# A change to a kernel

A Trainium2 kernel in raw Bass for eight cores. Each change is traced through the code before it is run; then its result is given, and at the end why.

## The inputs

From the reference program:

~~~python
kernel_name = 'mk_adaln_d1_jaxref_r4_36fe0e'
_drawn_inputs = setup_inputs
def setup_inputs(seed: int=0):
    np.random.seed(seed)
    _w = jnp.asarray
    def _L0_attn_setup():
        import jax, jax.numpy as jnp
        import numpy as np
        B, S, H_DIM = (2, 512, 512)
        N_HEADS, D_HEAD = (16, 128)
        key = jax.random.key(seed)
        k1, k2, k3 = jax.random.split(key, 3)
        x = jax.random.normal(k1, (B, S, H_DIM), dtype=jnp.float32)
        w_qkv = jax.random.normal(k2, (H_DIM, 3 * N_HEADS * D_HEAD), dtype=jnp.float32) * 0.02
        w_o = jax.random.normal(k3, (N_HEADS * D_HEAD, H_DIM), dtype=jnp.float32) * 0.02
        return {'x': x, 'w_qkv': w_qkv, 'w_o': w_o}
    _L0_attn_in = _L0_attn_setup()
    def _L0_ffn_setup():
        import jax, jax.numpy as jnp
        import numpy as np
        DIM = 512
        HID = 1408
        ZERO_POINT = 128.0
        def _qlinear(x, wq, scale):
            W = (wq.astype(jnp.float32) - ZERO_POINT) * scale[:, None]
            return jnp.einsum('bsd,hd->bsh', x, W)
        key = jax.random.key(seed)
        ks = jax.random.split(key, 7)
        B, S = (4, 512)
        sg = jax.random.uniform(ks[1], (HID,)) * (0.02 / np.sqrt(DIM)) + 0.0001
        su = jax.random.uniform(ks[3], (HID,)) * (0.02 / np.sqrt(DIM)) + 0.0001
        sd = jax.random.uniform(ks[5], (DIM,)) * (0.02 / np.sqrt(HID)) + 0.0001
        return {'x': jax.random.normal(ks[0], (B, S, DIM), dtype=jnp.float32), 'wq_gate': jax.random.randint(ks[2], (HID, DIM), 0, 64, dtype=jnp.int32), 's_gate': sg, 'wq_up': jax.random.randint(ks[4], (HID, DIM), 0, 64, dtype=jnp.int32), 's_up': su, 'wq_down': jax.random.randint(ks[6], (DIM, HID), 0, 64, dtype=jnp.int32), 's_down': sd}
    _L0_ffn_in = _L0_ffn_setup()
    _L0_c = _w((lambda *s: np.random.randn(*s).astype(np.float32) * 0.05)(8, 512))
    _L0_wmod = _w((lambda *s: np.random.randn(*s).astype(np.float32) * 0.05)(512, 6 * 512) * 512 ** (-0.5))
    _d = {'L0_attn_x': _L0_attn_in['x'], 'L0_attn_w_qkv': _L0_attn_in['w_qkv'], 'L0_attn_w_o': _L0_attn_in['w_o'], 'L0_ffn_wq_gate': _L0_ffn_in['wq_gate'], 'L0_ffn_s_gate': _L0_ffn_in['s_gate'], 'L0_ffn_wq_up': _L0_ffn_in['wq_up'], 'L0_ffn_s_up': _L0_ffn_in['s_up'], 'L0_ffn_wq_down': _L0_ffn_in['wq_down'], 'L0_ffn_s_down': _L0_ffn_in['s_down'], 'L0_c': _L0_c, 'L0_wmod': _L0_wmod}
    _x0 = _d['L0_attn_x']
    _d['L0_attn_x'] = jax.random.normal(jax.random.fold_in(jax.random.key(seed), 1), (8, 512, 512), dtype=_x0.dtype)
    del _x0
    return _d
def setup_inputs(seed=0):
    import zlib
    import numpy as np
    out = dict(_drawn_inputs(seed))
    spreads = {}
    factors = {'L0_ffn_s_gate': 8.0, 'L0_ffn_s_up': 8.0, 'L0_ffn_s_down': 8.0}
    for name, (base, spread) in spreads.items():
        noise = np.random.default_rng([zlib.crc32(name.encode()), seed]).standard_normal(out[name].shape)
        drawn = base * np.exp(spread * noise) if base else spread * noise
        out[name] = jnp.asarray(drawn.astype(out[name].dtype))
    for name, factor in factors.items():
        out[name] = (out[name] * factor).astype(out[name].dtype)
    return out
~~~

## The kernel

This version passes the check below. Parts that the changes do not touch are left out, as marked.

~~~python
import concourse.bass as bass
from concourse import mybir
from contextlib import ExitStack
B, S, D = 8, 512, 512
HEADS, DH = 16, 128
HID = 1408
P = 128
KT = D // P
ST = S // P
HT = HID // P
HALF = S // 2
GROUP = 4
SLOTS = 2 * GROUP
LAST = HEADS - 1
RAW = 4
SPARE = 2
WO_RAW = 3
ZERO_POINT = 128.0
EPS = 1e-5
NARROW = 2.0 ** 24
SCALE = float(DH) ** -0.5
RSQRT_SEED = float(0x5F1FFFF9)
RSQRT_A, RSQRT_B = 0.703952253, 2.38924456
HALLEY = 0.375 * RSQRT_A
WARM_UP = 44
SPREAD = 96
HI, LO = 0, 1
SHIFT, SCALE1 = 0, 1
DVE_COLS = (1, 2, 3)
ROW_GA, ROW_SB, ROW_CB, ROW_GB = range(4)
GATE_A, GATE_B = 0, 1
BANK_K, BANK_QV, BANK_E, BANK_SUM = 4, 5, 6, 7
BANK_WIDE = 4
BANK_PART = 4
AHEAD = 4
PIECES = [(t, slice(0, D)) for t in range(ST - 1)] + [(ST - 1, slice(0, D // 2)), (ST - 1, slice(D // 2, D))]
POOL_ADDS, DVE_ADDS = (0, 3), (1, 2, 4)
SP_STORES, ACT_STORES = (0, 2, 4), (1, 3)
WO_IN_UNIT = {2: [0, 1], 3: [2, 3], **{u: [u] for u in range(4, LAST - 1)}, LAST - 1: [LAST - 1, LAST]}
PART_UNIT = {ROW_GA: -1, ROW_SB: 5, ROW_CB: 7, ROW_GB: 9}
PART_OF = {u: r for r, u in PART_UNIT.items()}
PROJECTED = LAST - 1 - GROUP
FOLD_FROM = 1
F = P // 2
FIRST_CHECK = 4
FIRST_LOAD = 2
CHECKED = [HT - 1 - c for c in range(HT)]
def adaln_block(nc, x, wqkv, wo, wffn, scale_gate, scale_up, scale_down, c, wmod_cols, wmod_rows, out):
    f32, f32r, i32 = mybir.dt.float32, mybir.dt.float32r, mybir.dt.int32
    ALU, ACT, AX = mybir.AluOpType, mybir.ActivationFunctionType, mybir.AxisListType
    ctx = ExitStack()
    with ctx:
        def sb(name, shape, dt):
            return ctx.enter_context(nc.sbuf_tensor(name, shape, dt))
        def sem(name):
            return ctx.enter_context(nc.semaphore(name))
        def as_f32(ap):
            return ap.bitcast(f32)
# ... lines 59 to 80 left out
        ones = sb("ones", [P, 1], f32)
# ... lines 82 to 84 left out
        cS = sb("cS", [P, KT], f32)
# ... lines 86 to 107 left out
        part, gate_sign = silu[:, 0, :], silu[:, 1, :]
        cols_part = {k: gate_sign[:, n * P:(n + 1) * P] for n, k in enumerate(DVE_COLS)}
        raw = w_int[:, :].rearrange("p (r n) -> p r n", r=RAW)
        spare = wqkv_raw[:, :, :, :, :].rearrange("p b a k n -> p b (a k n)").bitcast(i32)
        staged = as_f32(w_int[:, :])
        cols_in = staged[:, 0:2 * KT * D].rearrange("p (k j a m) -> p k j a m", k=KT, j=KT, a=2)
        row_in = [staged[:, 2 * KT * D:3 * KT * D].rearrange("p (j n) -> p j n", j=KT), hF, hF, hF]
        ps = [ctx.enter_context(nc.psum_tensor(f"bank{i}", [P, 512], f32)) for i in range(8)]
        upper = prob[0:F, 0, :]
        d_c, d_scale = sem("d_c"), sem("d_scale")
        d_x = [sem(f"d_x{t}") for t in range(ST)]
        d_cols = [sem(f"d_cols{k}") for k in range(KT)]
        d_row = [sem(f"d_row{r}") for r in range(4)]
        d_wqk = [sem(f"d_wqk{i}") for i in range(2)]
        d_wv = [sem(f"d_wv{i}") for i in range(2)]
        d_w0 = [sem(f"d_w0_{a}") for a in "qkv"]
        d_wo = [sem(f"d_wo{i}") for i in range(WO_RAW)]
        d_int = [sem(f"d_int{i}") for i in range(RAW)]
        d_spare = [sem(f"d_spare{i}") for i in range(SPARE)]
        d_out = [sem(f"d_out{n}") for n in range(len(PIECES))]
        s_const, s_ones, s_cs = sem("s_const"), sem("s_ones"), sem("s_cs")
        s_colpart, s_cols, s_mod1 = sem("s_colpart"), sem("s_cols"), sem("s_mod1")
        s_part, s_parthi, s_partlo, s_row, s_guard, s_rowdone = (sem("s_part"), sem("s_parthi"), sem("s_partlo"),
                                                                 sem("s_row"), sem("s_guard"), sem("s_rowdone"))
        s_chain, s_xn, s_shift, s_xn_act = sem("s_chain"), sem("s_xn"), sem("s_shift"), sem("s_xn_act")
        s_xT, s_hF, s_hhi = sem("s_xT"), sem("s_hF"), sem("s_hhi")
        s_hlo_dve, s_hlo_pool = sem("s_hlo_dve"), sem("s_hlo_pool")
        s_wqkhi, s_wqklo, s_wvhi, s_wvlo = sem("s_wqkhi"), sem("s_wqklo"), sem("s_wvhi"), sem("s_wvlo")
        s_w0hi = sem("s_w0hi")
        s_wogate, s_wohi, s_wolo = sem("s_wogate"), sem("s_wohi"), sem("s_wolo")
        s_q, s_k, s_v = sem("s_q"), sem("s_k"), sem("s_v")
        s_qhi, s_qlo, s_khi, s_klo = sem("s_qhi"), sem("s_qlo"), sem("s_khi"), sem("s_klo")
        s_score, s_max, s_prob, s_inv = sem("s_score"), sem("s_max"), sem("s_prob"), sem("s_inv")
        s_psum, s_sumhi, s_sumlo, s_sum = sem("s_psum"), sem("s_sumhi"), sem("s_sumlo"), sem("s_sum")
        s_upper, s_fold = sem("s_upper"), sem("s_fold")
        s_vraw, s_vsum, s_vhi, s_vlo = sem("s_vraw"), sem("s_vsum"), sem("s_vhi"), sem("s_vlo")
        s_e, s_acc, s_before = sem("s_e"), sem("s_acc"), sem("s_before")
        s_square, s_wide, s_widemm, s_wide_count = sem("s_square"), sem("s_wide"), sem("s_widemm"), sem("s_wide_count")
        s_guhi, s_gulo, s_dhi, s_dlo = sem("s_guhi"), sem("s_gulo"), sem("s_dhi"), sem("s_dlo")
        s_gate, s_up, s_silu, s_hid, s_hidhi, s_hidlo = (sem("s_gate"), sem("s_up"), sem("s_silu"), sem("s_hid"),
                                                         sem("s_hidhi"), sem("s_hidlo"))
        s_down, s_total, s_gated = sem("s_down"), sem("s_total"), sem("s_gated")
        s_fin_dve, s_fin_pool = sem("s_fin_dve"), sem("s_fin_pool")
# ... lines 151 to 153 left out
        DVE_LO = [(0, 1, 2, 3), (0, 3), (0, 2, 3)]
        POOL_LO = [[k for k in range(KT) if k not in ks] for ks in DVE_LO]
        def item(which, k):
            return KT * which + k
        def int_loads(tile):
            return sum(1 for t in CHECKED if t % RAW == tile % RAW)
        def ffn_raw(t):
            slot = t if t < RAW + SPARE else t - RAW - SPARE
            return raw[:, slot, :] if slot < RAW else spare[:, slot - RAW, :]
        def wait_ffn_raw(engine, t):
            if t < RAW:
                engine.wait_ge(d_int[t], 16 * int_loads(t))
            elif t < RAW + SPARE:
                engine.wait_ge(d_spare[t - RAW], 16)
            elif t < 2 * RAW + SPARE:
                engine.wait_ge(d_int[t - RAW - SPARE], 16 * (int_loads(t - RAW - SPARE) + 1))
            else:
                engine.wait_ge(d_spare[t - 2 * RAW - SPARE], 32)
        def store(engine, n):
            t, cols = PIECES[n]
            if n in POOL_ADDS:
                engine.wait_ge(s_fin_pool, POOL_ADDS.index(n) + 1)
            else:
                engine.wait_ge(s_fin_dve, DVE_ADDS.index(n) + 1)
            engine.dma_start(out_v[t, :, cols], res[:, t, cols]).then_inc(d_out[n], 16)
        def e_done(group):
            return ST * (group + 1)
        def ffn_weights(t, part_, p):
            if t % AHEAD < 2:
                return w_hl[:, t % AHEAD, p, part_ * D:(part_ + 1) * D]
            if t % AHEAD == 2:
                return (q_hl, k_hl, sum_hl)[part_][:, p, :]
            return wo_hl[:, part_, p, :]
        def probs(u, j):
            return prob[:, j, :] if u == LAST and j < 2 else ps[j][:, :]
        def folds(u):
            return FOLD_FROM <= u < LAST
        def bank_cols(k):
            return 6 + k % 2
        def bank_v(h):
            return BANK_QV if h else BANK_E
        def gate_bank(t):
            return 2 * (t - 2) if t in (2, 3) else 4 + t % 2
        def up_bank(t):
            return 2 * (t - 2) + 1 if t in (2, 3) else 6 + t % 2
        def banks_before(t):
            return t - 4 if t < 6 else t - 2
        def transposed(half, k):
            if half == 0:
                return ps[k // 2][:, k % 2 * HALF:(k % 2 + 1) * HALF]
            return ps[4 + k][:, HALF:S]
        @block.sync
        def _(sp):
            def load_w0(a):
                sp.dma_start(wqkv_raw[:, 0, a, :, :], wqkv[0, :, a, :, :]).then_inc(d_w0[a], 16)
            def load_wqk(h):
                if h >= 2:
                    sp.wait_ge(s_wqklo, 2 * (h - 1))
                sp.dma_start(wqkv_raw[:, h % 2, 0:2, :, :], wqkv[h, :, 0:2, :, :]).then_inc(d_wqk[h % 2], 16)
            def load_wv(h):
                if h >= 2:
                    sp.wait_ge(s_wvlo, h - 1)
                sp.dma_start(wqkv_raw[:, h % 2, 2, :, :], wqkv[h, :, 2, :, :]).then_inc(d_wv[h % 2], 16)
            def load_wo(h):
                sp.dma_start(wo_raw[:, h % WO_RAW, :], wo[h * DH:(h + 1) * DH, :]).then_inc(d_wo[h % WO_RAW], 16)
            def load_int(tile):
                sp.dma_start(raw[:, tile % RAW, :], wffn[tile, :, :]).then_inc(d_int[tile % RAW], 16)
            def load_row(r):
                sp.dma_start(row_in[r][:, :, :], wmod_rows[r, :, :, :]).then_inc(d_row[r], 16)
            for t in range(ST):
                sp.dma_start(res[:, t, :], x_v[t, :, :]).then_inc(d_x[t], 16)
            for k in range(KT):
                sp.dma_start(cols_in[:, k, :, :, :], wmod_cols[k, :, :, :, :]).then_inc(d_cols[k], 16)
                if k == 2:
                    load_w0(0)
# ... lines 229 to 242 left out
            for u in range(HEADS):
# ... lines 244 to 255 left out
                if n == 0:
                    sp.wait_ge(s_cols, KT)
                    sp.wait_ge(s_part, KT)
                if RAW <= n < HT:
# ... lines 260 to 281 left out
        def _(pool):
            pool.memset(ones[:, :], 1.0).then_inc(s_const, 1)
            pool.memset(neg_zero[:, :], -ZERO_POINT).then_inc(s_const, 1)
            pool.memset(shift_scale0[:, SHIFT:SHIFT + 1], 0.0).then_inc(s_const, 1)
            pool.memset(shift_scale0[:, SCALE1:SCALE1 + 1], 1.0).then_inc(s_const, 1)
            pool.memset(ident[:, :], 0.0).then_inc(s_const, 1)
            pool.wait_ge(s_const, 5)
            pool.affine_select(out=ident[:, :], in_=ident[:, :], compare_op=ALU.not_equal, fill=1.0, base=0,
                               pattern=[[-1, P]], channel_multiplier=1).then_inc(s_const, 1)
            def split_part(h, a):
                cols = slice(a * D, (a + 1) * D)
                return pool.tensor_tensor(w_hl[:, h % 2, LO, cols],
                                          wqkv_raw[:, h % 2, a, :, :].rearrange("p k n -> p (k n)"),
                                          as_f32(w_hl[:, h % 2, HI, cols]), ALU.subtract)
            def split_wqk(h, parts=(0, 1)):
                for a in parts:
                    pool.wait_ge(s_wqkhi, 2 * h - 1)
                    split_part(h, a).then_inc(s_wqklo, 1)
            def split_wv(h):
                pool.wait_ge(s_wvhi, h + 1)
                split_part(h, 2).then_inc(s_wvlo, 1)
            def gate_wo(h):
                pool.wait_ge(s_rowdone, 1)
                pool.wait_ge(d_wo[h % WO_RAW], 16 * (h // WO_RAW + 1))
                pool.tensor_tensor(wo_raw[:, h % WO_RAW, :], wo_raw[:, h % WO_RAW, :], gates[:, GATE_A, :], ALU.mult).then_inc(s_wogate, 1)
            def split_wo(h):
                pool.wait_ge(s_wohi, h + 1)
                pool.tensor_tensor(wo_hl[:, h % SLOTS, LO, :], wo_raw[:, h % WO_RAW, :], as_f32(wo_hl[:, h % SLOTS, HI, :]),
                                   ALU.subtract).then_inc(s_wolo, 1)
            def v_lo(u):
                pool.wait_ge(s_vhi, u + 1)
                pool.tensor_tensor(v_hl[:, u % SLOTS, LO, :], v_sum[:, :], as_f32(v_hl[:, u % SLOTS, HI, :]),
                                   ALU.subtract).then_inc(s_vlo, 1)
            def split_h(which, cols):
                for k in POOL_LO[which]:
                    pool.wait_ge(s_hhi, item(which, k) + 1)
                    pool.tensor_tensor(hT_hl[:, LO, k, cols], hF[:, k, cols], as_f32(hT_hl[:, HI, k, cols]),
                                       ALU.subtract).then_inc(s_hlo_pool, 1)
            for a in range(2):
                pool.wait_ge(d_w0[a], 16)
                pool.tensor_copy(w_hl[:, 0, HI, a * D:(a + 1) * D],
                                 wqkv_raw[:, 0, a, :, :].rearrange("p k n -> p (k n)")).then_inc(s_w0hi, 1)
                pool.wait_ge(s_w0hi, a + 1)
                split_part(0, a).then_inc(s_wqklo, 1)
            split_wv(0)
            split_wqk(1)
            for u in range(LAST):
                if u + 2 < HEADS:
                    split_wqk(u + 2)
                if u:
                    v_lo(u - 1)
                heads = WO_IN_UNIT.get(u, [])
                for h in heads:
                    gate_wo(h)
                if u + 1 < HEADS:
                    split_wv(u + 1)
                if not folds(u):
                    pool.wait_ge(s_sumhi, u + 1)
                    pool.tensor_tensor(sum_hl[:, LO, :], prob_sum[:, :], as_f32(sum_hl[:, HI, :]), ALU.subtract).then_inc(s_sumlo, 1)
                for h in heads:
                    split_wo(h)
# ... lines 343 to 345 left out
            for n in POOL_ADDS:
                t, cols = PIECES[n]
                pool.wait_ge(s_gated, n + 1)
                pool.tensor_tensor(res[:, t, cols], res[:, t, cols], down[:, t, cols], ALU.add).then_inc(s_fin_pool, 1)
        @block.scalar
        def _(act):
            act.dma_start(cT[:, :], c).then_inc(d_c, 16)
            act.preload_act_table(ACT.Silu)
            act.wait_ge(d_c, 16)
            act.activation(cS[:, :], cT[:, :], ACT.Silu).then_inc(s_cs, 1)
            act.preload_act_table(ACT.Exp)
            act.wait_ge(s_const, 6)
            act.activation(ones_r[:, :], ident[:, :], ACT.Copy, scale=0.0, bias=1.0).then_inc(s_ones, 1)
            def wv_hi0():
                act.wait_ge(d_w0[2], 16)
                act.activation(w_hl[:, 0, HI, 2 * D:3 * D], wqkv_raw[:, 0, 2, :, :].rearrange("p k n -> p (k n)"),
                               ACT.Copy).then_inc(s_wvhi, 1)
            def wqk_hi(h):
                act.wait_ge(d_wqk[h % 2], 16 * ((h + 1) // 2))
                if h >= 2:
                    act.wait_ge(s_k, h - 1)
                act.activation(w_hl[:, h % 2, HI, 0:2 * D],
                               wqkv_raw[:, h % 2, 0:2, :, :].rearrange("p a k n -> p (a k n)"), ACT.Copy).then_inc(s_wqkhi, 2)
            def wv_hi(h):
                act.wait_ge(d_wv[h % 2], 16 * ((h + 1) // 2))
                if h >= 2:
                    act.wait_ge(s_v, h - 1)
                act.activation(w_hl[:, h % 2, HI, 2 * D:3 * D],
                               wqkv_raw[:, h % 2, 2, :, :].rearrange("p k n -> p (k n)"), ACT.Copy).then_inc(s_wvhi, 1)
            def wo_hi(h):
                act.wait_ge(s_wogate, h + 1)
                if h >= SLOTS:
                    act.wait_ge(s_e, e_done(h // GROUP - 2))
                act.activation(wo_hl[:, h % SLOTS, HI, :], wo_raw[:, h % WO_RAW, :], ACT.Copy).then_inc(s_wohi, 1)
            def q_hi(h):
                act.wait_ge(s_q, h + 1)
                act.activation(q_hl[:, HI, :], ps[BANK_QV][:, :], ACT.Copy, scale=SCALE).then_inc(s_qhi, 1)
            def k_hi(h):
                act.wait_ge(s_k, h + 1)
                act.activation(k_hl[:, HI, :], ps[BANK_K][:, :], ACT.Copy).then_inc(s_khi, 1)
            def exps(u):
                if u:
                    act.wait_ge(s_psum, u)
                if u == LAST:
                    act.wait_ge(s_fold, LAST - FOLD_FROM)
                for j in range(ST):
                    act.wait_ge(s_max, ST * u + j + 1)
                    act.activation(probs(u, j), ps[j][:, :], ACT.Exp, bias=neg_max[:, j:j + 1],
                                   accum_out=row_sum[:, j:j + 1]).then_inc(s_prob, 1)
            def upper_half(u):
                act.wait_ge(s_psum, u + 1)
                if u > FOLD_FROM:
                    act.wait_ge(s_fold, u - FOLD_FROM)
                act.activation(upper, ps[ST - 1][F:P, :], ACT.Copy).then_inc(s_upper, 1)
            def sum_hi(u):
                if u:
                    act.wait_ge(s_sum, u)
                if folds(u):
                    act.wait_ge(s_fold, u - FOLD_FROM + 1)
                    act.activation(sum_hl[0:F, HI, :], ps[ST - 1][0:F, :], ACT.Copy).then_inc(s_sumhi, 1)
                else:
                    act.wait_ge(s_psum, u + 1)
                    act.activation(sum_hl[:, HI, :], prob_sum[:, :], ACT.Copy).then_inc(s_sumhi, 1)
            def v_copy(u):
                act.wait_ge(s_v, u + 1)
                if u:
                    act.wait_ge(s_vsum, u)
                act.activation(v_raw[:, :], ps[bank_v(u)][:, :], ACT.Copy).then_inc(s_vraw, 1)
            def v_hi(u):
                act.wait_ge(s_vsum, u + 1)
                if u >= SLOTS:
                    act.wait_ge(s_e, e_done(u // GROUP - 2))
                act.activation(v_hl[:, u % SLOTS, HI, :], v_sum[:, :], ACT.Copy).then_inc(s_vhi, 1)
            def part_hi(n):
                act.wait_ge(s_part, KT * ((ROW_GA, ROW_GB)[n] + 1))
                act.activation(part_hl[:, HI, :], part, ACT.Copy).then_inc(s_parthi, 1)
            def square(n):
                tile = CHECKED[n]
                loads = sum(1 for t in CHECKED[:n + 1] if t % RAW == tile % RAW)
                act.wait_ge(d_int[tile % RAW], 16 * loads)
                keep = tile < RAW
                if keep:
                    act.wait_ge(s_part, 4 * KT)
                act.activation(squared if keep else as_f32(raw[:, tile % RAW, :]), raw[:, tile % RAW, :], ACT.Square,
                               bias=neg_zero[:, :], accum_out=squares[:, n:n + 1]).then_inc(s_square, 1)
            def modulate(k, cols, in_, shift, scale):
                act.activation(hF[:, k, cols], in_, ACT.Identity, scale=scale, bias=shift).then_inc(s_hF, 1)
            def modulate_half(half):
                cols = slice(half * HALF, (half + 1) * HALF)
                for k in range(KT):
                    act.wait_ge(s_xT, KT + 2 * half + k // 2 + 1)
                    modulate(k, cols, transposed(half, k), mod2[:, SHIFT, k:k + 1], mod2[:, SCALE1, k:k + 1])
            def gate_up_weights(t):
# ... lines 439 to 454 left out
            def down_weights(t):
                if t >= AHEAD:
                    act.wait_ge(s_down, t - AHEAD + 1)
                elif t == 2:
                    act.wait_ge(s_sum, HEADS)
                act.activation(ffn_weights(t, 2, HI), ffn_raw(t)[:, 2 * D:3 * D], ACT.Copy,
                               bias=-ZERO_POINT).then_inc(s_dhi, 1)
# ... lines 462 to 464 left out
            for k in range(KT):
                act.wait_ge(s_xT, k + 1)
                act.wait_ge(s_mod1, k + 1)
                act.activation(ps[k][:, :], ps[k][:, :], ACT.Identity, scale=mod1[:, k, SCALE1:SCALE1 + 1],
                               bias=mod1[:, k, SHIFT:SHIFT + 1]).then_inc(s_hF, 1)
# ... lines 470 to 530 left out
        def _(dve):
            chain = [0]
            def steps_done():
                dve.wait_ge(s_chain, chain[0])
            def count(ins):
                ins.then_inc(s_chain, 1)
                chain[0] += 1
            def link(ins):
                count(ins)
                steps_done()
            def ln_stats(t):
                count(dve.bn_stats(bn[:, t, :], res[:, t, :]))
# ... lines 543 to 558 left out
            def normalise(t):
                dve.tensor_scalar(xn[:, t, :], res[:, t, :], mv[:, t, 0:1], rstd[:, t:t + 1],
                                  ALU.subtract, ALU.mult).then_inc(s_xn, 1)
            def h_hi(which, cols, k):
                dve.wait_ge(s_hF, item(which, k) + 1)
                dve.tensor_copy(hT_hl[:, HI, k, cols], hF[:, k, cols]).then_inc(s_hhi, 1)
            def h_lo(which, cols, k):
                dve.wait_ge(s_hhi, item(which, k) + 1)
                dve.tensor_tensor(hT_hl[:, LO, k, cols], hF[:, k, cols], as_f32(hT_hl[:, HI, k, cols]),
                                  ALU.subtract).then_inc(s_hlo_dve, 1)
            def split_h(which, cols):
                for pair in ((0, 1), (2, 3)):
                    for k in pair:
                        h_hi(which, cols, k)
                    for k in pair:
                        if k in DVE_LO[which]:
                            h_lo(which, cols, k)
            def maxima(u):
                for j in range(ST):
                    dve.wait_ge(s_score, ST * u + j + 1)
                    dve.tensor_reduce(neg_max[:, j:j + 1], ps[j][:, :], AX.X, ALU.max, negate=True).then_inc(s_max, 1)
            def sum_probs(u, between=None):
                dve.wait_ge(s_prob, ST * u + ST)
# ... lines 582 to 596 left out
            def sum_last():
# ... lines 598 to 600 left out
                dve.wait_ge(s_inv, ST * LAST + 1)
                dve.tensor_scalar(ps[2][:, :], ps[2][:, :], inv_sum[:, 2:3], None, ALU.mult).then_inc(s_inv, 1)
                dve.wait_ge(s_inv, ST * LAST + 2)
                dve.scalar_tensor_tensor(prob_sum[:, :], prob[:, 0, :], inv_sum[:, 0:1], ps[2][:, :],
                                         ALU.mult, ALU.add).then_inc(s_inv, 1)
                dve.wait_ge(s_inv, ST * LAST + 3)
                dve.scalar_tensor_tensor(ps[3][:, :], ps[3][:, :], inv_sum[:, 3:4], prob_sum[:, :],
                                         ALU.mult, ALU.add).then_inc(s_inv, 1)
                dve.wait_ge(s_inv, ST * LAST + 4)
                dve.scalar_tensor_tensor(prob_sum[:, :], prob[:, 1, :], inv_sum[:, 1:2], ps[3][:, :],
                                         ALU.mult, ALU.add).then_inc(s_psum, 1)
            def fold(u):
                dve.wait_ge(s_upper, u - FOLD_FROM + 1)
                dve.tensor_tensor(ps[ST - 1][0:F, :], ps[ST - 1][0:F, :], upper, ALU.add).then_inc(s_fold, 1)
            def sum_lo(u):
                dve.wait_ge(s_sumhi, u + 1)
                dve.tensor_tensor(sum_hl[F:P, HI, :], ps[ST - 1][0:F, :], as_f32(sum_hl[0:F, HI, :]),
                                  ALU.subtract).then_inc(s_sumlo, 1)
            def q_lo(h):
                dve.wait_ge(s_qhi, h + 1)
                dve.scalar_tensor_tensor(q_hl[:, LO, :], ps[BANK_QV][:, :], SCALE, as_f32(q_hl[:, HI, :]),
                                         ALU.mult, ALU.subtract).then_inc(s_qlo, 1)
            def k_lo(h):
                dve.wait_ge(s_khi, h + 1)
                dve.tensor_tensor(k_hl[:, LO, :], ps[BANK_K][:, :], as_f32(k_hl[:, HI, :]), ALU.subtract).then_inc(s_klo, 1)
            def scale_v(u):
                dve.wait_ge(s_vraw, u + 1)
                dve.wait_ge(s_sum, u + 1)
                if u:
                    dve.wait_ge(s_vlo, u)
                dve.tensor_tensor(v_sum[:, :], v_raw[:, :], ps[BANK_SUM][:, :], ALU.mult).then_inc(s_vsum, 1)
            def accumulate(n, t, bank):
                dve.wait_ge(s_e, n + 1)
                dve.tensor_tensor(res[:, t, :], ps[bank][:, :], res[:, t, :], ALU.add).then_inc(s_acc, 1)
            def row_part(r, blocks=range(KT)):
                dve.wait_ge(d_row[r], 16)
                if r:
                    dve.wait_ge(s_row, r)
                total = part if r else ps[BANK_SUM][:, :]
                if 0 in blocks:
                    dve.tensor_scalar(total, row_in[r][:, 0, :], cS[:, 0:1], None, ALU.mult).then_inc(s_part, 1)
                for j in blocks:
                    if j == 0:
                        continue
                    dve.wait_ge(s_part, KT * r + j)
                    dve.scalar_tensor_tensor(total if j < KT - 1 else part, row_in[r][:, j, :], cS[:, j:j + 1], total,
                                             ALU.mult, ALU.add).then_inc(s_part, 1)
            def part_lo(n):
                dve.wait_ge(s_parthi, n + 1)
                dve.tensor_tensor(part_hl[:, LO, :], part, as_f32(part_hl[:, HI, :]), ALU.subtract).then_inc(s_partlo, 1)
            def row_finish(r):
                dve.wait_ge(s_row, r + 1)
                if r in (ROW_SB, ROW_CB):
                    kind = SHIFT if r == ROW_SB else SCALE1
                    dve.tensor_scalar(mod2[:, kind, :], ps[BANK_SUM][:, 0:KT], float(kind == SCALE1), None, ALU.add).then_inc(s_rowdone, 1)
                    return
                n = (ROW_GA, ROW_GB).index(r)
# ... lines 658 to 660 left out
                dve.wait_ge(s_guard, steps + 1)
                dve.scalar_tensor_tensor(gate, ps[BANK_SUM][:, :], 4.0, gate_sign, ALU.mult, ALU.mult).then_inc(s_guard, 1)
                dve.wait_ge(s_guard, steps + 2)
                if r == ROW_GB:
                    gate_end(n).then_inc(s_guard, 1)
                    dve.wait_ge(s_guard, steps + 3)
                    dve.wait_ge(d_scale, 48)
                    dve.tensor_tensor(gate, gate, sd_row[:, :], ALU.mult).then_inc(s_rowdone, 1)
            def gate_end(n):
                gate = gates[:, n, :]
                return dve.scalar_tensor_tensor(gate, gate, 0.5, gate_sign, ALU.max, ALU.mult)
            def gate_a_end():
                dve.wait_ge(s_guard, 2)
                gate_end(GATE_A).then_inc(s_rowdone, 1)
                dve.sem_inc(s_guard, 2)
            def col_part(k, between=None):
                n = DVE_COLS.index(k)
                dve.wait_ge(d_cols[k], 16)
                dve.wait_ge(s_cs, 1)
                total = ps[BANK_PART][:, n * P:(n + 1) * P]
                cols = lambda j: cols_in[:, k, j, SCALE1, :]
                dve.tensor_scalar(total, cols(0), cS[:, 0:1], None, ALU.mult).then_inc(s_colpart, 1)
                if between:
                    between()
                for j in range(1, KT):
                    dve.wait_ge(s_colpart, KT * n + j)
                    dve.scalar_tensor_tensor(total if j < KT - 1 else cols_part[k], cols(j), cS[:, j:j + 1], total,
                                             ALU.mult, ALU.add).then_inc(s_colpart, 1)
            def mod1_cols(k):
                dve.wait_ge(s_cols, k + 1)
                dve.tensor_tensor(mod1[:, k, :], ps[bank_cols(k)][:, 0:2 * SPREAD:SPREAD], shift_scale0[:, :],
                                  ALU.add).then_inc(s_mod1, 1)
            def h_lo_first(k):
                dve.wait_ge(s_hhi, k + 1)
                dve.tensor_tensor(hT_hl[:, LO, k, :], ps[k][:, :], as_f32(hT_hl[:, HI, k, :]), ALU.subtract).then_inc(s_hlo_dve, 1)
            dve.wait_ge(s_const, 4)
            for t in range(ST):
                dve.wait_ge(d_x[t], 16)
                ln_stats(t)
            ln_rstd(range(ST))
            normalise(0)
            dve.scalar_tensor_tensor(xn_shift[:, :], mv[:, ST - 1, 0:1], -1.0, rstd[:, ST - 1:ST], ALU.mult, ALU.mult).then_inc(s_shift, 1)
            for t in range(1, ST - 1):
                normalise(t)
            mod1_cols(0)
            col_part(1)
            col_part(2, lambda: mod1_cols(1))
            h_lo_first(0)
            mod1_cols(2)
            col_part(3)
            h_lo_first(1)
            mod1_cols(3)
            for k in range(2, KT):
                h_lo_first(k)
            row_part(ROW_GA, range(KT - 1))
            q_lo(0)
            k_lo(0)
            row_part(ROW_GA, [KT - 1])
            for u in range(HEADS):
                starts, ends = PART_OF.get(u), PART_OF.get(u - 1)
                if 0 <= u - 1 - GROUP < PROJECTED:
                    accumulate(u - 1 - GROUP, (u - 1) % ST, BANK_E)
                maxima(u)
                if u:
                    scale_v(u - 1)
                if ends in (ROW_GA, ROW_GB):
                    part_lo((ROW_GA, ROW_GB).index(ends))
                if u < LAST:
                    sum_probs(u, [None, lambda: q_lo(u + 1)])
                    k_lo(u + 1)
                else:
                    sum_last()
                if folds(u):
                    fold(u)
# ... lines 735 to 759 left out
            def accumulate_last(t):
                accumulate(PROJECTED + t, t, t)
                dve.wait_ge(s_acc, PROJECTED + t + 1)
                ln_stats(t)
# ... lines 764 to 777 left out
            def gate_up_lo(t):
                dve.wait_ge(s_guhi, 2 * (t + 1))
                for a in range(2):
                    lo_part(t, a).then_inc(s_gulo, 1)
            def down_lo(t):
                dve.wait_ge(s_dhi, t + 1)
                lo_part(t, 2).then_inc(s_dlo, 1)
            def lo_part(t, a):
                return dve.scalar_tensor_tensor(ffn_weights(t, a, LO), ffn_raw(t)[:, a * D:(a + 1) * D], -ZERO_POINT,
                                                as_f32(ffn_weights(t, a, HI)), ALU.add, ALU.subtract)
            def ffn(narrow):
# ... lines 789 to 795 left out
                for t in range(HT):
                    dve.wait_ge(s_silu, t + 1)
                    dve.wait_ge(s_up, t + 1)
                    dve.scalar_tensor_tensor(hidF[:, t % 2, :], ps[up_bank(t)][:, :], su_col[:, t:t + 1], silu[:, t % 2, :],
                                             ALU.mult, ALU.mult).then_inc(s_hid, 1)
                    dve.wait_ge(s_hid, t + 1)
                    if t >= 4:
# ... lines 803 to 817 left out
            def gated(n, t, cols):
                dve.wait_ge(s_total, t + 1)
                into = down[:, t, cols] if n in POOL_ADDS else ps[t][:, cols]
                dve.tensor_tensor(into, ps[t][:, cols], gates[:, GATE_B, cols], ALU.mult).then_inc(s_gated, 1)
            def add(n, t, cols):
                dve.wait_ge(s_gated, n + 1)
                dve.tensor_tensor(res[:, t, cols], ps[t][:, cols], res[:, t, cols], ALU.add).then_inc(s_fin_dve, 1)
            gated(0, *PIECES[0])
            for n in (1, 2):
# ... lines 827 to 832 left out
        def _(pe):
            ALL_PASSES = ((LO, HI), (HI, LO), (HI, HI))
            def product(out_, lhsT_hl, rhs_hl, start, stop, passes=ALL_PASSES):
                for n, (left, right) in enumerate(passes):
                    ins = pe.matmul(out_, lhsT_hl(left), rhs_hl(right), start=start and n == 0,
                                    stop=stop and n == len(passes) - 1)
                return ins
            def wait_h(which, k):
                for ks, s_hlo in ((DVE_LO, s_hlo_dve), (POOL_LO, s_hlo_pool)):
                    if k in ks[which]:
                        pe.wait_ge(s_hlo, sum(len(before) for before in ks[:which]) + ks[which].index(k) + 1)
            def products_of_h(out_, weights, which, cols, steps, start, stop):
                for n, (k, (left, right)) in enumerate(steps):
                    if right == HI:
                        pe.wait_ge(s_hhi, item(which, k) + 1)
                    else:
                        wait_h(which, k)
                    ins = pe.matmul(out_, weights(left, k), hT_hl[:, right, k, cols], start=start and n == 0,
                                    stop=stop and n == len(steps) - 1)
                return ins
            def project_first_q(his, los, start, stop):
                steps = [(k, (w, HI)) for k in his for w in (HI, LO)] + [(k, (HI, LO)) for k in los]
                return products_of_h(ps[BANK_QV][:, :], lambda p, k: w_hl[:, 0, p, k * DH:(k + 1) * DH], 0, slice(0, S),
                                     steps, start, stop)
            def project(a, h, bank, blocks=range(KT)):
                for k in blocks:
                    o = a * D + k * DH
                    last = product(ps[bank][:, :], lambda p: w_hl[:, h % 2, p, o:o + DH],
                                   lambda p: hT_hl[:, p, k, :], k == 0, k == KT - 1)
                if blocks[-1] == KT - 1:
                    last.then_inc((s_q, s_k, s_v)[a], 1)
            def project_q(h, blocks=range(KT)):
                pe.wait_ge(s_wqklo, 2 * h + 1)
                if h <= 2:
                    pe.wait_ge(s_qlo, h)
                else:
                    pe.wait_ge(s_vraw, h - 1)
                project(0, h, BANK_QV, blocks)
            def project_k(h, blocks=range(KT)):
                pe.wait_ge(s_wqklo, 2 * h + 2)
                project(1, h, BANK_K, blocks)
            def project_v(h, blocks=range(KT)):
                pe.wait_ge(s_wvlo, h + 1)
                if 0 < h < LAST:
                    pe.wait_ge(s_qlo, h + 2)
                elif h == LAST:
                    pe.wait_ge(s_vraw, h)
                project(2, h, bank_v(h), blocks)
            def scores(u):
                pe.wait_ge(s_qlo, u + 1)
                pe.wait_ge(s_klo, u + 1)
                if u:
                    pe.wait_ge(s_psum, u)
                for j in range(ST):
                    if folds(u - 1) and j == ST - 1:
                        pe.wait_ge(s_sumlo, u)
                    product(ps[j][:, :], lambda p: q_hl[:, p, j * P:(j + 1) * P], lambda p: k_hl[:, p, :],
                            True, True).then_inc(s_score, 1)
            def query_sums(u):
                pe.wait_ge(s_sumlo, u + 1)
# ... lines 893 to 905 left out
            def project_out(bank, t, heads, start, stop):
                for h in heads:
                    ins = product(ps[bank][:, :], lambda p: v_hl[:, h % SLOTS, p, t * P:(t + 1) * P],
                                  lambda p: wo_hl[:, h % SLOTS, p, :], start and h == heads[0], stop and h == heads[-1])
                return ins
            def project_group(u):
                group, t = u // GROUP - 1, u % ST
                heads = range(GROUP * group, GROUP * (group + 1))
                pe.wait_ge(s_vlo, heads[-1] + 1)
                pe.wait_ge(s_wolo, heads[-1] + 1)
                if u > GROUP:
                    pe.wait_ge(s_acc, u - GROUP)
                project_out(BANK_E, t, heads, True, True).then_inc(s_e, 1)
            def modulation_row(u, r):
                if u:
                    pe.wait_ge(s_vsum, u)
                if r in (ROW_GA, ROW_GB):
                    pe.wait_ge(s_partlo, (ROW_GA, ROW_GB).index(r) + 1)
                    for p in (LO, HI):
                        ins = pe.matmul(ps[BANK_SUM][:, :], ones_r[:, :], part_hl[:, p, :], start=p == LO, stop=p == HI)
                else:
                    pe.wait_ge(s_part, KT * (r + 1))
                    for k in range(KT):
                        ins = pe.matmul(ps[BANK_SUM][:, k:k + 1], part[:, k * P:(k + 1) * P], ones[:, :], start=True, stop=True)
                ins.then_inc(s_row, 1)
            def warm(count):
                for i in range(count):
                    pe.transpose(ps[7][:, i % 4 * P:(i % 4 + 1) * P], ident[:, :], ident[:, :])
            def modulation_col(k, a):
                column = ps[bank_cols(k)][:, a * SPREAD:(a + 1) * SPREAD]
                if k >= 2 and a == SHIFT:
                    pe.wait_ge(s_mod1, k - 1)
                if k in DVE_COLS and a == SCALE1:
                    pe.wait_ge(s_colpart, KT * (DVE_COLS.index(k) + 1))
                    ins = pe.matmul(column, cols_part[k], ones[:, :].broadcast_to([P, SPREAD]), start=True, stop=True)
                else:
                    pe.wait_ge(d_cols[k], 16)
                    for j in range(KT):
                        ins = pe.matmul(column, cols_in[:, k, j, a, :], cS[:, j:j + 1].broadcast_to([P, SPREAD]),
                                        start=j == 0, stop=j == KT - 1)
                if a == SCALE1:
                    ins.then_inc(s_cols, 1)
            def transpose_tile(t):
                half, o = t // 2, t % 2 * P
                pe.wait_ge(s_xn, ST + t)
                for k in range(KT):
                    ins = pe.transpose(transposed(half, k)[:, o:o + P], xn[:, t, k * P:(k + 1) * P], ident[:, :])
                    if t % 2 and k % 2:
                        ins.then_inc(s_xT, 1)
            def gate_up(t, cols, passes, which=None, done=True, between=None):
                for half, (bank, sem_done, sem_read) in enumerate(((gate_bank(t), s_gate, s_silu), (up_bank(t), s_up, s_hid))):
                    if t >= AHEAD:
                        pe.wait_ge(sem_read, banks_before(t) + 1)
                    weights = lambda p, k: ffn_weights(t, half, p)[:, k * P:(k + 1) * P]
# ... lines 960 to 970 left out
            def project_down(t, tiles, passes):
                for j in tiles:
                    ins = product(ps[j][:, :], lambda p: hid_hl[:, t % 4, p, j * P:(j + 1) * P],
                                  lambda p: ffn_weights(t, 2, p), t == 0, t == HT - 1, passes)
                return ins
# ... lines 976 to 979 left out
                def wait_down(t):
                    pe.wait_ge(s_hidlo, t + 1)
                    pe.wait_ge(d_ready, t + 1)
                def transpose_second():
                    for t in (2, 3):
                        transpose_tile(t)
# ... lines 986 to 1010 left out
                for j in range(ST):
                    if j > 1:
                        project_down(a, (j,), down_passes)
                    if j:
                        project_down(b, (j,), down_passes)
                    project_down(last, (j,), down_passes).then_inc(s_total, 1)
            pe.wait_ge(s_const, 6)
            with pe.Fori(0, WARM_UP // 4):
                warm(4)
            pe.wait_ge(s_cs, 1)
            modulation_col(0, SHIFT)
            modulation_col(0, SCALE1)
            for t in range(ST):
                if t < ST - 1:
                    pe.wait_ge(s_xn, t + 1)
                else:
                    pe.wait_ge(s_xn_act, 1)
                for k in range(KT):
                    ins = pe.transpose(ps[k][:, t * P:(t + 1) * P], xn[:, t, k * P:(k + 1) * P], ident[:, :])
                    if t == ST - 1:
                        ins.then_inc(s_xT, 1)
            modulation_col(1, SHIFT)
            modulation_col(1, SCALE1)
            modulation_col(2, SHIFT)
            modulation_col(2, SCALE1)
            modulation_col(3, SHIFT)
            pe.wait_ge(s_wqklo, 1)
            project_first_q([0], [0], True, False)
            project_first_q([1], [], False, False)
            modulation_col(3, SCALE1)
            first_k = (lambda p: w_hl[:, 0, p, D:D + DH]), (lambda p: hT_hl[:, p, 0, :])
            pe.wait_ge(s_w0hi, 2)
            product(ps[BANK_K][:, :], *first_k, True, False, ((HI, LO), (HI, HI)))
            project_first_q([], [1], False, False)
            pe.wait_ge(s_wqklo, 2)
            product(ps[BANK_K][:, :], *first_k, False, False, ((LO, HI),))
            project_k(0, [1])
            project_first_q([2], [2], False, False)
            project_k(0, [2])
            project_first_q([3], [3], False, True).then_inc(s_q, 1)
            project_k(0, [3])
            pe.wait_ge(s_ones, 1)
            project_v(0, range(KT - 1))
            for u in range(LAST):
                scores(u)
                if u:
                    query_sums(u - 1)
                project_q(u + 1, range(1, KT) if u == 1 else range(KT))
                project_k(u + 1)
                if u == 0:
                    project_v(0, [KT - 1])
                    project_q(2, [0])
# ... lines 1063 to 1085 left out
            pe.wait_ge(s_wide, 2)
            pe.matmul(ps[BANK_WIDE][0:1, 0:1], wide[:, :], ones[:, :], start=True, stop=True).then_inc(s_widemm, 1)
            pe.wait_ge(s_vlo, HEADS)
            pe.wait_ge(s_wolo, HEADS)
            for t in (0, 1):
                project_out(t, t, [LAST], False, True).then_inc(s_e, 1)
            project_out(2, 2, [*early, LAST - 1, LAST], False, True).then_inc(s_e, 1)
            project_out(3, 3, before, True, False).then_inc(s_before, 1)
            for t in (0, 1):
                transpose_tile(t)
            project_out(3, 3, [*early, LAST - 1, LAST], False, True).then_inc(s_e, 1)
            pe.wait_ge(s_wide_count, 1)
            wide_weights = pe.value_load(wide_count[0:1, 0:1], min_val=0, max_val=P)
# ... lines 1099 to 1102 left out
def kernel(**inputs):
# ... lines 1104 to 1126 left out
    t = {name: nc.dram_tensor(name, v.shape, _mybir.dt.from_np(v.dtype), kind="ExternalInput").ap() for name, v in maps[0].items()}
    out = nc.dram_tensor("out", (S, D), _mybir.dt.float32, kind="ExternalOutput").ap()
# ... lines 1129 to 1133 left out
~~~

## The check

Each version is built for the chip and then run in the instruction-level simulator with its race detector on. The run must end, and the outputs must be finite and agree with the reference within bounds. A version can fail by a data race, a semaphore race, a deadlock, NaN or inf, wrong values, a read of memory that it has not written, or a refusal by the build. The simulator fills memory that was never written with NaN and refuses most reads of bytes that still belong to an earlier tile. The race detector takes semaphore waits and drains, with what follows from them, as order. Queue order serves between TensorE's matmuls and transposes, except in the row-tile case below; on another engine it does not order a compute instruction's write after an earlier compute instruction's read, whatever the distance. It also counts as data races, when nothing orders them, two engines on one PSUM bank and 32-partition quadrant, reads included; two matmuls from different row tiles of one tiling mode into one bank and quadrant; and two Pool instructions in which different Q7 cores both read or both write the same 16 partitions, the cores being counted from each operand's start partition. A wait on an engine's compute instruction covers its earlier compute instructions. Most reads of SBUF or PSUM bytes last written under another tensor's name are refused, padding included.

## Change 1, to the kernel above

~~~diff
--- before.py
+++ after.py
@@ -22,11 +22,12 @@
 RSQRT_SEED = float(0x5F1FFFF9)
 RSQRT_A, RSQRT_B = 0.703952253, 2.38924456
 HALLEY = 0.375 * RSQRT_A
-WARM_UP = 44
+WARM_UP = 48
 SPREAD = 96
 HI, LO = 0, 1
 SHIFT, SCALE1 = 0, 1
 DVE_COLS = (1, 2, 3)
+POOL_COL = 1
 ROW_GA, ROW_SB, ROW_CB, ROW_GB = range(4)
 GATE_A, GATE_B = 0, 1
 BANK_K, BANK_QV, BANK_E, BANK_SUM = 4, 5, 6, 7
@@ -126,7 +127,7 @@
         d_spare = [sem(f"d_spare{i}") for i in range(SPARE)]
         d_out = [sem(f"d_out{n}") for n in range(len(PIECES))]
         s_const, s_ones, s_cs = sem("s_const"), sem("s_ones"), sem("s_cs")
-        s_colpart, s_cols, s_mod1 = sem("s_colpart"), sem("s_cols"), sem("s_mod1")
+        s_colpart, s_colpool, s_cols, s_mod1 = sem("s_colpart"), sem("s_colpool"), sem("s_cols"), sem("s_mod1")
         s_part, s_parthi, s_partlo, s_row, s_guard, s_rowdone = (sem("s_part"), sem("s_parthi"), sem("s_partlo"),
                                                                  sem("s_row"), sem("s_guard"), sem("s_rowdone"))
         s_chain, s_xn, s_shift, s_xn_act = sem("s_chain"), sem("s_xn"), sem("s_shift"), sem("s_xn_act")
@@ -317,6 +318,14 @@
                     pool.wait_ge(s_hhi, item(which, k) + 1)
                     pool.tensor_tensor(hT_hl[:, LO, k, cols], hF[:, k, cols], as_f32(hT_hl[:, HI, k, cols]),
                                        ALU.subtract).then_inc(s_hlo_pool, 1)
+            pool.wait_ge(d_cols[POOL_COL], 16)
+            pool.wait_ge(s_cs, 1)
+            pool.wait_ge(s_xn, 1)
+            pool.tensor_tensor(part.rearrange("p (j m) -> p j m", j=KT), cols_in[:, POOL_COL, :, SHIFT, :],
+                               cS[:, :].unsqueeze(2).broadcast_to([P, KT, P]), ALU.mult).then_inc(s_colpool, 1)
+            for n, half in enumerate((2 * P, P)):
+                pool.wait_ge(s_colpool, n + 1)
+                pool.tensor_tensor(part[:, 0:half], part[:, 0:half], part[:, half:2 * half], ALU.add).then_inc(s_colpool, 1)
             for a in range(2):
                 pool.wait_ge(d_w0[a], 16)
                 pool.tensor_copy(w_hl[:, 0, HI, a * D:(a + 1) * D],
@@ -705,12 +714,10 @@
             mod1_cols(0)
             col_part(1)
             col_part(2, lambda: mod1_cols(1))
+            col_part(3, lambda: mod1_cols(2))
             h_lo_first(0)
-            mod1_cols(2)
-            col_part(3)
-            h_lo_first(1)
             mod1_cols(3)
-            for k in range(2, KT):
+            for k in range(1, KT):
                 h_lo_first(k)
             row_part(ROW_GA, range(KT - 1))
             q_lo(0)
@@ -935,7 +942,10 @@
                 column = ps[bank_cols(k)][:, a * SPREAD:(a + 1) * SPREAD]
                 if k >= 2 and a == SHIFT:
                     pe.wait_ge(s_mod1, k - 1)
-                if k in DVE_COLS and a == SCALE1:
+                if (k, a) == (POOL_COL, SHIFT):
+                    pe.wait_ge(s_colpool, 3)
+                    ins = pe.matmul(column, part[:, 0:P], ones[:, :].broadcast_to([P, SPREAD]), start=True, stop=True)
+                elif k in DVE_COLS and a == SCALE1:
                     pe.wait_ge(s_colpart, KT * (DVE_COLS.index(k) + 1))
                     ins = pe.matmul(column, cols_part[k], ones[:, :].broadcast_to([P, SPREAD]), start=True, stop=True)
                 else:
@@ -1029,15 +1039,16 @@
                     ins = pe.transpose(ps[k][:, t * P:(t + 1) * P], xn[:, t, k * P:(k + 1) * P], ident[:, :])
                     if t == ST - 1:
                         ins.then_inc(s_xT, 1)
+            modulation_col(2, SHIFT)
             modulation_col(1, SHIFT)
             modulation_col(1, SCALE1)
-            modulation_col(2, SHIFT)
             modulation_col(2, SCALE1)
             modulation_col(3, SHIFT)
             pe.wait_ge(s_wqklo, 1)
-            project_first_q([0], [0], True, False)
+            project_first_q([0], [], True, False)
             project_first_q([1], [], False, False)
             modulation_col(3, SCALE1)
+            project_first_q([], [0], False, False)
             first_k = (lambda p: w_hl[:, 0, p, D:D + DH]), (lambda p: hT_hl[:, p, 0, :])
             pe.wait_ge(s_w0hi, 2)
             product(ps[BANK_K][:, :], *first_k, True, False, ((HI, LO), (HI, HI)))
~~~

### Trace

1. The hunks in order.
 - `WARM_UP` goes from 44 to 48, so the `pe.Fori` runs 12 trips, not 11, writing bank 7. New constant `POOL_COL = 1`.
 - New semaphore `s_colpool`.
 - Pool: one multiply and two adds into `part` (`silu[:, 0, :]`), reading `cols_in` block 1 SHIFT and `cS`, placed before the head-0 weight split.
 - DVE: `mod1_cols(2)` moves inside `col_part(3)`; `h_lo_first(0)` follows it; `h_lo_first(1)` goes after `mod1_cols(3)`.
 - PE `modulation_col`: case (1, SHIFT) waits `s_colpool` 3 and multiplies `part[:, 0:P]` by ones.
 - PE order: `modulation_col(2, SHIFT)` comes first; the (HI, LO) pass of block 0 of the first q moves behind `modulation_col(3, SCALE1)`.

2. Warm-up. `WARM_UP // 4` = 12, and `warm(4)` writes `ps[7]` columns 0 to 511 on PE. The next writer of bank 7 is `modulation_col(1, SHIFT)`, also PE. No other engine touches bank 7 before that: `mod1_cols(1)` waits `s_cols` 2. Harmless.

3. Shapes of the Pool multiply. `cols_in` divides 2·4·512 = 4096 columns as k=4, j=4, a=2, m=128, so `cols_in[:, 1, :, 0, :]` is [128, 4, 128]. `cS` is [P, 4]; unsqueezed at 2 and broadcast it is [128, 4, 128] with an inner step of 0. `part` is split as (j m) = 4×128, which needs 512 columns; `part_hi` and `modulation_row` use it as 512 wide. All three operands are in SBUF, which Pool may access. `staged` is an fp32 view and `cS` is fp32. `part` is fp32: the code already multiplies `part` slices by `ones` on PE, and subtracts from `part` in `part_lo`. Legal.

4. Arithmetic of the reduction. Trip n=0, half=256: `part[0:256] += part[256:512]`, giving j0+j2 and j1+j3. Trip n=1, half=128: `part[0:128] += part[128:256]`, giving all four. The matmul `part[:, 0:P]` against ones sums over partitions, which equals Σ_j cols_in[j]ᵀ·cS[j] in the old branch. The output width is SPREAD = 96 either way, and `mod1_cols` reads columns 0 and 96. Values agree up to fp32 rounding.

5. Does each Pool instruction see the earlier one finished? The multiply raises `s_colpool` to 1 and trip 0 waits 1; its add raises it to 2 and trip 1 waits 2; the last makes 3 and PE waits 3. Only Pool increments it. The Trainium skill says consecutive Pool instructions are no barrier between Q7 cores, but here each pair has a completion wait, and all operands start at partition 0. The in-place output coincides exactly with in0, and in1 is disjoint from it.

6. Inputs of the Pool work. `cols_in` block 1 is waited by `d_cols[1]` at 16, and `cS` by `s_cs` 1. `pool.wait_ge(s_xn, 1)` is met by `normalise(0)`; `s_xn` is raised in order by DVE, and DVE needs only `s_const` 4 from Pool, raised earlier. `ln_rstd` is partly unseen, but no printed increment after this point on Pool feeds it.

7. Who overwrites the bytes next? `part` is next written by DVE in `row_part(ROW_GA, [KT - 1])`, after `mod1_cols(3)` waited `s_cols` 4. That count comes from PE `modulation_col(3, SCALE1)`, later than the matmul reading `part` and covering it; that matmul in turn waited for `s_colpool` 3. Write-after-read and write-after-write are both ordered. The cols area of `w_int` is refilled by SP only after `sp.wait_ge(s_cols, KT)`, which covers Pool's read through the same chain.

8. Banks under the new PE order. `bank_cols` gives 6, 7, 6, 7. `modulation_col(2, SHIFT)` waits `s_mod1` 1, so DVE has read bank 6 for column 0. Columns 1 then use bank 7, and `modulation_col(2, SCALE1)` uses bank 6 at columns 96 to 191. Its start flag clears bits of bank 6, but the SHIFT group there is already finished and its data stay. DVE does not read bank 6 again until `s_cols` 3. `mod1_cols(1)` reads bank 7 while PE may write bank 6. `modulation_col(3, SHIFT)` waits `s_mod1` 2 before touching bank 7. Counts on `s_cols` still rise in the order 0, 1, 2, 3.

9. Was the removed PE wait on `d_cols[1]` carrying anything else? PE no longer reads block 1 from `cols_in`; its SCALE1 goes through `cols_part[1]`, and `col_part(1)` itself waits `d_cols[1]`.

10. Can DVE and PE block each other? DVE: `mod1_cols(0)` needs `s_cols` 1, done before the tile transposes. `col_part(1)` brings `s_colpart` to 4. `col_part(2)` issues its j=0 then waits `s_cols` 2; PE needs `s_mod1` 1, `s_colpool` 3 and `s_colpart` 4, all available. `col_part(2)` ends at 8. `col_part(3)` issues j=0 (9), then `mod1_cols(2)` waits `s_cols` 3; PE's `modulation_col(2, SCALE1)` needs 8. Then j=1 waits 9, 2 waits 10, 3 waits 11, ending at 12. No cycle.

11. PE between: `modulation_col(3, SHIFT)`, then `s_wqklo` 1 from Pool, whose new work has no dependence on later PE work. `project_first_q([0], [])` and `([1], [])` need `s_hhi` 1 and 2, and the printed ACT loop needs `s_mod1` 1 and 2 for those. Then `modulation_col(3, SCALE1)` needs 12, reachable as above. `project_first_q([], [0])` waits `s_hlo_dve` 1, given by `h_lo_first(0)` right after `col_part(3)`. DVE's `mod1_cols(3)` waits `s_cols` 4, issued before that PE wait. Closed both ways. Some ACT lines there are unseen.

12. First-q accumulation. His: 0, 1, then 2, 3; los: 0, 1, 2, 3. Start is on the first (HI, HI) of block 0, stop on the last (HI, LO) of block 3. An empty `los` or `his` leaves `steps` non-empty, so `ins` is bound. The following `product(ps[BANK_K]...)` reads LO block 0 without its own wait, but `project_first_q([], [0])` still precedes it and waits. Bank 4 holds DVE's partials until `s_colpart` 12, which PE waited for just before.

13. DVE's own bank 7 reuse: `mod1_cols(3)` reads it and `row_part(ROW_GA)` writes it. Between them `h_lo_first(3)` waits `s_hhi` 4, which follows from ACT's wait on `s_mod1` 4, so the read is complete. The moved `h_lo_first(1)` only shifts a read of `ps[1]`; PE's scores writing that bank wait for `s_qlo`, from a later DVE instruction.

14. Weighing. No fault was found. The riskiest new access is Pool's early use of `part`, closed by `mod1_cols(3)` waiting `s_cols` before DVE rewrites it. What remains is the builder's acceptance of the unsqueezed broadcast operand and the unseen ACT lines. The forecast is a pass.

Verdict before the run: it passes the check (chance of passing: 89 in 100).

### Result

The version passed the check. It also gave the right result on a Trainium2 chip.

## Why change 1 passed

A near version failed with a data race:

~~~text
RaceCondition: Single-core race (core 0)
READ(cS) without proper synchronization with prior op WRITE(cS) which is Activation instruction #2, but this READ is only synchronized with Activation instructions through #0.
Prior Instruction I-464 : ACT Activation wait:S[d_c]>=16 out=[dt.float32@cS_set:[[4, 128], [1, 4]]] in=[dt.float32@cT_set:[[4, 128], [1, 4]], 0, 1, 0] func=ActivationFunctionType.Silu  update:S[s_cs]++1
Current Instruction I-232 :  PL TensorTensor wait:S[s_xn]>=1 out=[dt.float32@silu_set:[[1024, 128], [1, 512]]] in=[dt.float32@w_int_set+1024:[[6144, 128], [256, 4], [1, 128]], dt.float32@cS_set:[[4, 128], [1, 4], [0, 128]]] op=AluOpType.mult  update:S[s_colpool]++1
~~~

From that version to this one:

~~~diff
--- before.py
+++ after.py
@@ -320,4 +320,5 @@
                                        ALU.subtract).then_inc(s_hlo_pool, 1)
             pool.wait_ge(d_cols[POOL_COL], 16)
+            pool.wait_ge(s_cs, 1)
             pool.wait_ge(s_xn, 1)
             pool.tensor_tensor(part.rearrange("p (j m) -> p j m", j=KT), cols_in[:, POOL_COL, :, SHIFT, :],
~~~

The new Pool multiply reads two inputs from different producers: `cols_in[:, POOL_COL, :, SHIFT, :]`, filled by a DMA, and `cS`, written by ACT's Silu with `.then_inc(s_cs, 1)`. The easiest place to break is `cS`: `d_cols` covers only the DMA, and `s_xn` is raised by DVE's `normalise(0)`. In the printed DVE lines up to `normalise(0)`, the waits are on `s_const`, `d_x` and DVE's own `s_chain`, so `s_xn` brings no knowledge of `cS`. `pool.wait_ge(s_cs, 1)` closes it directly.

The near version lacks only that line. Its message names the pair: I-464, the ACT Activation that updates `s_cs`, and I-232, the Pool TensorTensor, whose printed wait is `S[s_xn]>=1`. It calls I-232 synchronized with Activation only through #0, while the write is #2. The deciding rule, that a cross-engine read needs a wait which follows from the write, comes from the check and this message.

PE formerly read block 1 SHIFT after its own `pe.wait_ge(s_cs, 1)`; moving the product to Pool left that wait behind, so Pool needed its own.

The rest of the chain holds: each add waits for `s_colpool`, PE waits for 3, and DVE rewrites `part` only after `mod1_cols(3)` has waited for `s_cols` 4.

The trace in hindsight. The forecast was right. Step 6 decided it, pairing `cS` with `s_cs` 1 and `cols_in` with `d_cols[1]` at 16, though the last step ranked the reuse of `part` as riskier. Steps 5 and 7 closed the `s_colpool` and `s_cols` chains; the recounts of 12 warm-up trips, 512 columns and `s_colpart` 12 agree with the code. Step 11 rested partly on ACT lines left out, and step 6 noted that `ln_rstd` is partly unseen. The pass settles the doubt over the builder's acceptance of the unsqueezed broadcast operand, and shows no deadlock in that run.

To carry over. When a product moves to another engine, list each operand's producer and check that the new engine itself waits for each; a wait on a third engine counts only if that engine had already waited for the producer.
